# Start-up of the fused attention and expert block reordered: weight, table and gain loads, the output-projection transpose, and the bias and gate preparation interleaved with the first pipeline steps

A Trainium2 kernel in raw Bass, reviewed for correctness before it was run.

## The reference

~~~python
import numpy as np
import jax
import jax.numpy as jnp
def _softmax(x, axis=-1):
    return jax.nn.softmax(x, axis=axis)
def _gelu(x):
    return jax.nn.gelu(x, approximate=True)
def _silu(x):
    return jax.nn.silu(x)
def _sigmoid(x):
    return jax.nn.sigmoid(x)
def _layernorm(x, axis=-1, eps=1e-05):
    m = jnp.mean(x, axis=axis, keepdims=True)
    v = jnp.var(x, axis=axis, keepdims=True)
    return (x - m) / jnp.sqrt(v + eps)
def _scatter_add(tgt, idx, src, axis=0):
    return tgt.at[idx].add(src)
def _segment_sum(src, seg, n):
    return jax.ops.segment_sum(src, seg, n)
kernel_name = 'mk_flamingo_gated_d1_seqx_r8_8a1ce5'
def setup_inputs(seed: int=0):
    np.random.seed(seed)
    _w = jnp.asarray
    def _rec_inputs():
        import jax
        import jax.numpy as jnp
        _rk = jax.random.key(seed)
        x = -0.0002928 + 1 * jax.random.normal(jax.random.fold_in(_rk, 1), (128, 64, 128), jnp.float32)
        _lenS = 64 - jax.random.randint(jax.random.fold_in(_rk, 7), (128,), 0, max(1, 64 // 4) + 1, jnp.int32)
        _lenS2 = 64 - jax.random.randint(jax.random.fold_in(_rk, 8), (128,), 0, max(1, 64 // 4) + 1, jnp.int32)
        _ctx_1024P = jax.random.normal(jax.random.fold_in(_rk, 11), (128, 16, 128), jnp.float32)
        _ctx_1024c = jax.random.dirichlet(jax.random.fold_in(_rk, 511), 0.3 * jnp.ones((16,), jnp.float32), (128, 64))
        _ctx_1024t = jnp.einsum('bsk,bkd->bsd', _ctx_1024c, _ctx_1024P)
        _ctx_1024t = _ctx_1024t * jax.lax.rsqrt(jnp.mean(jnp.square(_ctx_1024t)) + 1e-12) * 0.953939
        ctx_1024 = -1.39393e-06 + 0.999914 * (_ctx_1024t + 0.3 * jax.random.normal(jax.random.fold_in(_rk, 611), (128, 64, 128), jnp.float32))
        _g = jax.random.normal(jax.random.fold_in(_rk, 9001), (2, 1), jnp.float32)
        _g = jnp.sign(_g) * jnp.maximum(jnp.abs(_g), 1.0) + (_g == 0) * 1.0
        g_xattn = _g[0]
        g_ffn = _g[1]
        return (x, ctx_1024, g_xattn, g_ffn)
    x, ctx_1024, g_xattn, g_ffn = _rec_inputs()
    def _L0_xattn_setup():
        import jax, jax.numpy as jnp
        import numpy as np
        D_MODEL = 128
        N_HEADS = 16
        BATCH = 2
        SEQ = 256
        def _rope(x):
            d = x.shape[-1]
            half = d // 2
            seq = x.shape[-2]
            pos = jnp.arange(seq, dtype=jnp.float32)
            theta = 1.0 / 10000.0 ** (2.0 * jnp.arange(half, dtype=jnp.float32) / d)
            ang = pos[:, None] * theta[None, :]
            sin, cos = (jnp.sin(ang), jnp.cos(ang))
            x1 = x[..., 0::2]
            x2 = x[..., 1::2]
            r1 = x1 * cos - x2 * sin
            r2 = x1 * sin + x2 * cos
            return jnp.stack([r1, r2], axis=-1).reshape(x.shape)
        key = jax.random.key(seed)
        ks = jax.random.split(key, 8)
        s = 1.0 / np.sqrt(D_MODEL)
        return {'q': jax.random.normal(ks[0], (BATCH, SEQ, D_MODEL), jnp.float32), 'k': jax.random.normal(ks[1], (BATCH, SEQ, D_MODEL), jnp.float32), 'v': jax.random.normal(ks[2], (BATCH, SEQ, D_MODEL), jnp.float32), 'Wq': jax.random.normal(ks[3], (D_MODEL, D_MODEL), jnp.float32) * s, 'Wk': jax.random.normal(ks[4], (D_MODEL, D_MODEL), jnp.float32) * s, 'Wv': jax.random.normal(ks[5], (D_MODEL, D_MODEL), jnp.float32) * s, 'Wp': jax.random.normal(ks[6], (D_MODEL, D_MODEL), jnp.float32) * s, 'bp': jax.random.normal(ks[7], (D_MODEL,), jnp.float32) * s}
    _L0_xattn_all = _L0_xattn_setup()
    _L0_xattn_in = {k: v for k, v in _L0_xattn_all.items() if k in ('Wq', 'Wk', 'Wv', 'Wp', 'bp')}
    del _L0_xattn_all
    def _L0_ffn_setup():
        import jax, jax.numpy as jnp
        import numpy as np
        NUM_EXPERTS = 8
        TOP_K = 2
        key = jax.random.key(seed)
        ks = jax.random.split(key, 5)
        B, L, E, H, N = (2, 256, 128, 256, NUM_EXPERTS)
        return {'x': jax.random.normal(ks[0], (B, L, E), dtype=jnp.float32), 'gate_kernel': jax.random.normal(ks[1], (E, N), dtype=jnp.float32) / np.sqrt(E), 'w0_kernel': jax.random.normal(ks[2], (N, E, H), dtype=jnp.float32) / np.sqrt(E), 'w1_kernel': jax.random.normal(ks[3], (N, E, H), dtype=jnp.float32) / np.sqrt(E), 'wo_kernel': jax.random.normal(ks[4], (N, H, E), dtype=jnp.float32) / np.sqrt(H)}
    _L0_ffn_all = _L0_ffn_setup()
    _L0_ffn_in = {k: v for k, v in _L0_ffn_all.items() if k in ('gate_kernel', 'w0_kernel', 'w1_kernel', 'wo_kernel')}
    del _L0_ffn_all
    return {'x': x, 'ctx_1024': ctx_1024, 'g_xattn': g_xattn, 'g_ffn': g_ffn, 'L0_xattn_Wq': _L0_xattn_in['Wq'], 'L0_xattn_Wk': _L0_xattn_in['Wk'], 'L0_xattn_Wv': _L0_xattn_in['Wv'], 'L0_xattn_Wp': _L0_xattn_in['Wp'], 'L0_xattn_bp': _L0_xattn_in['bp'], 'L0_ffn_gate_kernel': _L0_ffn_in['gate_kernel'], 'L0_ffn_w0_kernel': _L0_ffn_in['w0_kernel'], 'L0_ffn_w1_kernel': _L0_ffn_in['w1_kernel'], 'L0_ffn_wo_kernel': _L0_ffn_in['wo_kernel']}
def reference(x, ctx_1024, g_xattn, g_ffn, L0_xattn_Wq, L0_xattn_Wk, L0_xattn_Wv, L0_xattn_Wp, L0_xattn_bp, L0_ffn_gate_kernel, L0_ffn_w0_kernel, L0_ffn_w1_kernel, L0_ffn_wo_kernel):
    import jax
    import jax.numpy as jnp
    def _L0_xattn_ref(q, k, v, Wq, Wk, Wv, Wp, bp):
        import jax, jax.numpy as jnp
        import numpy as np
        D_MODEL = 128
        N_HEADS = 16
        BATCH = 2
        SEQ = 256
        def _rope(x):
            d = x.shape[-1]
            half = d // 2
            seq = x.shape[-2]
            pos = jnp.arange(seq, dtype=jnp.float32)
            theta = 1.0 / 10000.0 ** (2.0 * jnp.arange(half, dtype=jnp.float32) / d)
            ang = pos[:, None] * theta[None, :]
            sin, cos = (jnp.sin(ang), jnp.cos(ang))
            x1 = x[..., 0::2]
            x2 = x[..., 1::2]
            r1 = x1 * cos - x2 * sin
            r2 = x1 * sin + x2 * cos
            return jnp.stack([r1, r2], axis=-1).reshape(x.shape)
        h = N_HEADS
        b, s, d = q.shape
        dh = d // h
        qp = q @ Wq.T
        kp = k @ Wk.T
        vp = v @ Wv.T
        kp = _rope(kp)
        vp = _rope(vp)
        qh = qp.reshape(b, s, h, dh).transpose(0, 2, 1, 3)
        kh = kp.reshape(b, s, h, dh).transpose(0, 2, 1, 3)
        vh = vp.reshape(b, s, h, dh).transpose(0, 2, 1, 3)
        scores = jnp.einsum('bhqd,bhkd->bhqk', qh, kh) / jnp.sqrt(jnp.float32(dh))
        weights = jax.nn.softmax(scores, axis=-1)
        ctx = jnp.einsum('bhqk,bhkd->bhqd', weights, vh)
        ctx = ctx.transpose(0, 2, 1, 3).reshape(b, s, d)
        return ctx @ Wp.T + bp
    def _L0_ffn_ref(x, gate_kernel, w0_kernel, w1_kernel, wo_kernel):
        import jax, jax.numpy as jnp
        import numpy as np
        NUM_EXPERTS = 8
        TOP_K = 2
        B, L, E = x.shape
        gate_logits = jnp.einsum('ble,en->bln', x, gate_kernel)
        top_k_weights, top_k_indices = jax.lax.top_k(gate_logits, TOP_K)
        softmax_probs = jax.nn.softmax(top_k_weights.astype(jnp.float32), axis=-1)
        weights = jnp.zeros_like(gate_logits)
        b_idx = jnp.arange(B)[:, None, None]
        l_idx = jnp.arange(L)[:, None]
        weights = weights.at[b_idx, l_idx, top_k_indices].set(softmax_probs)
        layer_w0 = jnp.einsum('ble,neh->blnh', x, w0_kernel)
        layer_w1 = jnp.einsum('ble,neh->blnh', x, w1_kernel)
        layer_mult = jax.nn.silu(layer_w0) * layer_w1
        intermediate = jnp.einsum('blnh,nhe->blne', layer_mult, wo_kernel)
        output = jnp.einsum('blne,bln->ble', intermediate, weights)
        return output
    x = x + jnp.tanh(g_xattn[0]) * _L0_xattn_ref(_layernorm(x, axis=-1), ctx_1024, ctx_1024, L0_xattn_Wq, L0_xattn_Wk, L0_xattn_Wv, L0_xattn_Wp, L0_xattn_bp)
    x = x + jnp.tanh(g_ffn[0]) * _L0_ffn_ref(_layernorm(x, axis=-1), L0_ffn_gate_kernel, L0_ffn_w0_kernel, L0_ffn_w1_kernel, L0_ffn_wo_kernel)
    return x
_drawn_inputs = setup_inputs
def setup_inputs(seed=0):
    import zlib
    import numpy as np
    out = dict(_drawn_inputs(seed))
    spreads = {}
    factors = {}
    for name, (base, spread) in spreads.items():
        noise = np.random.default_rng([zlib.crc32(name.encode()), seed]).standard_normal(out[name].shape)
        drawn = base * np.exp(spread * noise) if base else spread * noise
        out[name] = jnp.asarray(drawn.astype(out[name].dtype))
    for name, factor in factors.items():
        out[name] = (out[name] * factor).astype(out[name].dtype)
    return out
~~~

## The kernel before

This version passed the check below.

Parts that the change does not touch are left out, as marked.

~~~python
from contextlib import ExitStack
import concourse.bass as bass
from concourse import mybir
F32 = mybir.dt.float32
BF16 = mybir.dt.bfloat16
F32R = mybir.dt.float32r
U32 = mybir.dt.uint32
ALU = mybir.AluOpType
ACT = mybir.ActivationFunctionType
AX_X = mybir.AxisListType.X
P = 128
NB, S, D = 128, 64, 128
H, DH = 16, 8
NT = NB * S // P
PAIRS = H // 2
E, HID = 8, 256
ET = 2 * P
CAP = NT * P + ET
SPARE = E
ZROWS = E * CAP + SPARE * ET
ROW = D + 2
EARLY = 3 * NT // 4
NET = 2 * NT * P // ET + E - 1
NFULL = 2 * EARLY * P // ET - (E - 1)
NEARLY = 2 * EARLY * P // ET + (E - 1)
SEG = 3 * E
NOWHERE = 2 * NT * P
EPS = 1e-5
SCALE = float(DH) ** -0.5
VW = 2 * (DH + 1)
VPAD = 64
VROW = (PAIRS - 1) * VW + VPAD
HALF = H // 2 * S
XW = D + E
# ... lines 35 to 62 left out
ATT_PE = Pipeline(NT, behind=0, ahead=5, unroll=8, steady=5, turns=5)
ATT_DVE = Pipeline(NT, behind=2, ahead=4, unroll=8, steady=7, turns=5)
ATT_ACT = Pipeline(NT, behind=6, ahead=1, unroll=8, steady=11, turns=5)
ATT_POOL = Pipeline(NT, behind=4, ahead=5, unroll=8, steady=9, turns=5)
EXPERTS = Pipeline(NET, behind=1, ahead=2, unroll=8, steady=10, turns=5)
CHUNK = 4
NCHUNK, CHUNKS_EARLY = NT // CHUNK, EARLY // CHUNK
COMBINE_AT = NET + 1 - CHUNKS_EARLY
# ... lines 71 to 86 left out
def flamingo_block(nc, A, out):
    with ExitStack() as ctx:
        def sb(name, shape, dt=F32):
            return ctx.enter_context(nc.sbuf_tensor(name, shape, dt))
        def ps(name, banks=1):
            return ctx.enter_context(nc.psum_tensor(name, [P, banks, 512] if banks > 1 else [P, 512], F32))
        def sem(name):
            return ctx.enter_context(nc.semaphore(name))
# ... lines 95 to 154 left out
        allone = sb("allone", [P, P], BF16)
        psH = [ps("psH0", 2), ps("psH1", 2)]
        psX = ps("psX")
        psK = ps("psK")
        psO = ps("psO")
        psG = ps("psG")
        wq_in, weights_in, gains_in, tables_in, gate_in = sem("wq_in"), sem("weights_in"), sem("gains_in"), sem("tables_in"), sem("gate_in")
        experts_in, first_in, tiles_in = sem("experts_in"), sem("first_in"), sem("tiles_in")
        ident_ready, zero_ready, ones_ready = sem("ident_ready"), sem("zero_ready"), sem("ones_ready")
        minus_ready = sem("minus_ready")
        wT_ps, wT_sb, tanh_ready, bias_ready = sem("wT_ps"), sem("wT_sb"), sem("tanh_ready"), sem("bias_ready")
        logit_ps, logit_ready, bpc_in = sem("logit_ps"), sem("logit_ready"), sem("bpc_in")
        st1_done, mv1_done, ve_done, rs_done, nm_done = sem("st1_done"), sem("mv1_done"), sem("ve_done"), sem("rs_done"), sem("nm_done")
        xc_ps, xc_sb = sem("xc_ps"), sem("xc_sb")
        q_ps, kv_ps, q_sb, rope_done = sem("q_ps"), sem("kv_ps"), sem("q_sb"), sem("rope_done")
        v9_done, kT_ps, k_sb = sem("v9_done"), sem("kT_ps"), sem("k_sb")
        s_ps, mx_done = [sem(f"s_ps{h}") for h in range(2)], [sem(f"mx_done{h}") for h in range(2)]
        shift_ps, exp_done = [sem(f"shift_ps{h}") for h in range(2)], [sem(f"exp_done{h}") for h in range(2)]
        p_ps, p_sb = [sem(f"p_ps{h}") for h in range(2)], [sem(f"p_sb{h}") for h in range(2)]
        pv_ps, rden_done, on_done = sem("pv_ps"), sem("rden_done"), sem("on_done")
        oT_ps, oT_sb, attn_ps, x1_done = sem("oT_ps"), sem("oT_sb"), sem("attn_ps"), sem("x1_done")
        st2_done, mv2_done, wq_step, gate_ps, gate_ready, wo_ready = sem("st2_done"), sem("mv2_done"), sem("wq_step"), sem("gate_ps"), sem("gate_ready"), sem("wo_ready")
        zn_done, lg_sb = sem("zn_done"), sem("lg_sb")
        kvr_done, top_done, idf_done = sem("kvr_done"), sem("top_done"), sem("idf_done")
        oh_done, gap_done, gaps_done, egap_done, chosen_done = sem("oh_done"), sem("gap_done"), sem("gaps_done"), sem("egap_done"), sem("chosen_done")
# ... lines 180 to 245 left out
        EARLY_READY, LATE_READY = 11, 20
# ... lines 247 to 249 left out
        with nc.Block() as block:
            @block.sync
            def _(sp):
                def scattered(t):
                    wait_for(sp, ve_done, t, back=-4)
                def load_ready(t):
                    wait_for(sp, tiles_in, t, back=1, per=16)
                    carry(sp)
                    wait_for(sp, xc_ps, t + 1, back=4)
                    wait_for(sp, st1_done, t + 1, back=4)
                def load(t):
                    carry(sp)
                    sp.dma_start(xring[:, t.buf(4):t.buf(4) + 2, :], two(x_d, t)).then_inc(tiles_in, 16)
                    sp.dma_start(cring[:, t.buf(4):t.buf(4) + 2, :], two(c_d, t)).then_inc(tiles_in, 16)
                def keep(t):
                    carry(sp)
                    sp.dma_start(two(xres, t), x1r[:, t.buf(4):t.buf(4) + 2, 0:D]).then_inc(x1_out[t.buf(4) // 2], 16)
                sp.dma_start(xring[:, 0, :], x_d[:, 0, :]).then_inc(first_in, 16)
                sp.dma_start(cring[:, 0, :], c_d[:, 0, :]).then_inc(first_in, 16)
                sp.dma_start(wnat[:, 0, :], A["L0_xattn_Wq"]).then_inc(wq_in, 16)
                sp.dma_start(wnat[:, 1, :], A["L0_xattn_Wk"]).then_inc(weights_in, 16)
                sp.dma_start(gatew[:, :], A["L0_ffn_gate_kernel"]).then_inc(gate_in, 16)
                sp.dma_start(hmask[:, :], A["head_mask"]).then_inc(tables_in, 16)
                sp.dma_start(bp[:, :], A["L0_xattn_bp"].unsqueeze(0).broadcast_to([P, D])).then_inc(tables_in, 16)
                sp.dma_start(bpc[:, :], A["L0_xattn_bp"].unsqueeze(1)).then_inc(bpc_in, 16)
                sp.dma_start(xring[:, 1, :], x_d[:, 1, :]).then_inc(tiles_in, 16)
                sp.dma_start(cring[:, 1, :], c_d[:, 1, :]).then_inc(tiles_in, 16)
                for t in range(2, 8, 2):
                    load_ready(Tile(4, None, t))
                    load(Tile(4, None, t))
                sp.dma_start(w01[:, :, 0, :], A["L0_ffn_w0_kernel"].rearrange("e d h -> d e h")).then_inc(experts_in, 16)
                sp.dma_start(w01[:, :, 1, :], A["L0_ffn_w1_kernel"].rearrange("e d h -> d e h")).then_inc(experts_in, 16)
                for e in range(E):
                    sp.dma_start(wo[:, e, :, :], A["L0_ffn_wo_kernel"][e].rearrange("(k h) d -> h k d", k=2)).then_inc(experts_in, 16)
                sp.wait_ge(e_const, 8)
                for n in range(SPARE):
                    sp.dma_start(lists[E * CAP + n * ET:E * CAP + (n + 1) * ET, :].rearrange("(p h) c -> p h c", h=2), pad[:, :, :]).then_inc(spare_out, 16)
                with sp.Fori(2, NT // 4) as turn:
                    for u in (0, 2):
                        wait_for(sp, x1_done, Tile(4, turn, u - 7))
# ... lines 290 to 349 left out
            def _(pe):
                def places(t):
# ... lines 352 to 354 left out
                    pe.matmul(psG[:, 384:384 + 4 * E], lower[:, :], chosen[:, :, :], start=True, stop=False)
                    pe.matmul(psG[:, 384:384 + 4 * E], allone[:, :], before[:, :, :], start=False, stop=True).then_inc(place_ps, 4)
                def count():
                    pe.matmul(psG[:, 0:E], allone[:, :], before[:, 0, :], start=True, stop=True).then_inc(count_ps, 1)
                def busy(n):
                    for _ in range(n):
                        pe.transpose(psO[:, 256:384], ident[:, :], ident[:, :])
                def attention_step(s):
                    def scores(t, h):
                        for b in range(2):
# ... lines 365 to 400 left out
                    if t := ATT_PE.at(s, 1):
                        wait_for(pe, oT_sb, t)
                        if static(s, -1):
                            pe.wait_ge(logit_ready, 4)
                        pe.matmul(psO[:, 368:368 + XW], xcT[:, t.buf(8), 0:P], idg[:, :], start=True, stop=False)
                        pe.matmul(psO[:, 368:368 + XW], oT[:, t.buf(2), :], wTg[:, :], start=False, stop=True).then_inc(attn_ps, 1)
                    if t := ATT_PE.at(s, 4):
                        if static(s, -3):
                            busy(3)
                        wait_for(pe, xc_sb, t)
                        wait_for(pe, k_sb, t, back=1)
                        pe.matmul(psK[:, 0:2 * D], xcT[:, t.buf(8), P:2 * P], wT[:, 1:3, :], start=True, stop=True).then_inc(kv_ps, 1)
                    if t := ATT_PE.at(s, 5):
                        rows_in(pe, t)
                        wait_for(pe, q_sb, t, back=1)
                        pe.transpose(psX[:, 0:P], xring[:, t.buf(4), :], ident[:, :])
                        pe.transpose(psX[:, P:2 * P], cring[:, t.buf(4), :], ident[:, :]).then_inc(xc_ps, 1)
                    if t := ATT_PE.at(s, 3):
                        wait_for(pe, k_sb, t)
# ... lines 420 to 475 left out
                                last = pe.matmul(psY[t.buf(2)][:, h * D:(h + 1) * D], hm[:, t.buf(2), k, h * P:(h + 1) * P],
                                                 wo[:, bass.ds(e, 1), k, :].squeeze(1), start=(k == 0), stop=(k == 1))
                        last.then_inc(y_ps, 1)
                def experts_step(s):
                    if static(s, EXPERTS.steady - 1):
                        pe.wait_ge(late_table, LATE_READY)
                    first_layer(s)
                    second_layer(s)
                pe.wait_ge(ident_ready, 2)
                busy(12)
                attention_step((None, ATT_PE.first))
                busy(6)
                pe.wait_ge(weights_in, 16 * 3)
                pe.wait_ge(wq_step, 3)
                for n in range(4):
                    last = pe.transpose(psH[0][:, 0, n * D:(n + 1) * D], wnat[:, n, :], ident[:, :])
                last.then_inc(wT_ps, 1)
                pe.wait_ge(gate_in, 16)
                pe.wait_ge(zero_ready, 3)
                pe.matmul(psG[:, 0:E], mean_of[:, :], gatew[:, :], start=True, stop=True).then_inc(gate_ps, 1)
                busy(4)
                pe.wait_ge(wT_sb, 2)
                pe.wait_ge(ones_ready, 1)
                pe.wait_ge(minus_ready, 1)
                pe.wait_ge(route_ready, 5)
                pe.wait_ge(gate_ready, 1)
                pe.wait_ge(bpc_in, 16)
                pe.matmul(psG[:, 2 * E:3 * E], wnat[:, 3, :], gatec[:, :], start=True, stop=True)
                pe.matmul(psG[:, 3 * E:4 * E], bpc[:, 0:1].broadcast_to([P, P]), gatec[:, :], start=True, stop=True).then_inc(logit_ps, 1)
                attention_step((None, ATT_PE.first + 1))
                busy(3)
                ATT_PE.run(pe, attention_step, since=ATT_PE.first + 2, until=NT - 3)
                for n in (exp_done[0], exp_done[1], p_sb[0], p_sb[1], q_sb, k_sb):
                    pe.wait_ge(n, NT)
                first_layer((None, -2))
                attention_step((None, NT - 2))
                first_layer((None, -1))
                attention_step((None, NT - 1))
                first_layer((None, 0))
                pe.wait_ge(wo_ready, E)
                pe.wait_ge(early_table, EARLY_READY)
                for n in (x1_done, oT_sb):
                    pe.wait_ge(n, NT)
                second_layer((None, 0))
                places(Tile(8, None, NT - 1))
                for n in (before_done, place_done):
                    pe.wait_ge(n, NT)
                count()
                EXPERTS.run(pe, experts_step, since=1)
            @block.scalar
            def _(act):
                act.dma_start(wnat[:, 2, :], A["L0_xattn_Wv"]).then_inc(weights_in, 16)
                act.dma_start(wnat[:, 3, :], A["L0_xattn_Wp"]).then_inc(weights_in, 16)
                act.dma_start(gcol[:, 0:1], A["g_xattn"].unsqueeze(0).broadcast_to([P, 1])).then_inc(gains_in, 16)
                act.dma_start(gcol[:, 1:2], A["g_ffn"].unsqueeze(0).broadcast_to([P, 1])).then_inc(gains_in, 16)
                act.dma_start(cosT[:, :], A["rope_cos"]).then_inc(tables_in, 16)
                act.dma_start(sinT[:, :], A["rope_sin"]).then_inc(tables_in, 16)
                def attention_step(s):
                    def exponentials(t, h):
                        nc.scalar.activation(ex[:, t.buf(2), h, :].rearrange("p (g c) -> p g c", g=2), psH[h][:, :, 0:256],
                                             ACT.Exp, scale=rs[:, t.buf(4) // 2, t.buf(2):t.buf(2) + 1]).then_inc(exp_done[h], 1)
                    def probabilities(t, h):
                        nc.scalar.copy(pT[:, t.buf(2), h, :].rearrange("p (g c) -> p g c", g=2),
                                       psH[h][:, :, 256:512]).then_inc(p_sb[h], 1)
                    if (t := ATT_ACT.at(s, -5)) and t.buf(4) == 3:
                        wait_for(act, gaps_done, t)
                        wait_for(act, weight_done, t, back=4)
                        nc.scalar.activation(egap[:, :], gaps[:, :], ACT.Tanh, scale=0.5).then_inc(egap_done, 4)
                    if t := ATT_ACT.at(s, -2):
                        wait_for(act, shift_ps[1], t)
# ... lines 546 to 553 left out
                    if t := ATT_ACT.at(s, 0):
                        wait_for(act, q_ps, t)
                        wait_for(act, s_ps[0], t, back=2)
                        nc.scalar.copy(qT[:, t.buf(2), :], psX[:, 2 * P:3 * P]).then_inc(q_sb, 1)
                    if t := ATT_ACT.at(s, -3):
                        wait_for(act, oT_ps, t)
                        wait_for(act, attn_ps, t, back=2)
                        nc.scalar.copy(oT[:, t.buf(2), :], psO[:, 240:368]).then_inc(oT_sb, 1)
                    if t := ATT_ACT.at(s, -2):
                        wait_for(act, p_ps[1], t)
# ... lines 564 to 586 left out
                    if s[0] is None and EARLY + 3 <= s[1] < EARLY + 3 + E:
                        e = s[1] - (EARLY + 3)
                        if e == 0:
                            act.wait_ge(experts_in, 16 * (2 + E))
                        nc.scalar.activation(wo[:, e, :, :], wo[:, e, :, :], ACT.Copy, scale=tg[:, 1:2]).then_inc(wo_ready, 1)
                    if t := ATT_ACT.at(s, 1):
                        wait_for(act, xc_ps, t)
                        wait_for(act, attn_ps, t, back=8)
                        nc.scalar.copy(xcT[:, t.buf(8), :], psX[:, 0:2 * P]).then_inc(xc_sb, 1)
                def weights(s):
                    if t := EXPERTS.at(s, 2):
                        e = expert(act, t)
                        wait_for(act, b_ps, t, back=2)
                        nc.scalar.copy(wcur[:, t.buf(2), :, :], w01[:, bass.ds(e, 1), :, :].squeeze(1)).then_inc(w_done, 1)
                def silu(s):
                    if t := EXPERTS.at(s, 1):
# ... lines 603 to 612 left out
                        last.then_inc(y_sb, 1)
                def store(k):
                    act.wait_ge(total_done, k + 1)
                    act.dma_start(o_c[:, k, :, :], xr_c[:, k, :, :]).then_inc(out_done, 16)
                def experts_step(s):
                    if static(s, EXPERTS.steady - 3):
                        act.wait_ge(late_table, LATE_READY)
                    weights(s)
                    silu(s)
                    outputs(s)
                    if s[0] is None and s[1] > COMBINE_AT:
                        store(s[1] - COMBINE_AT - 1)
                act.wait_ge(gains_in, 16 * 2)
                nc.scalar.activation(tg[:, :], gcol[:, :], ACT.Tanh).then_inc(tanh_ready, 1)
                attention_step((None, ATT_ACT.first))
                act.wait_ge(wT_ps, 1)
                nc.scalar.copy(wT[:, 0:3, :], psH[0][:, 0, 0:3 * D].rearrange("p (a b) -> p a b", a=3)).then_inc(wT_sb, 1)
                act.wait_ge(tanh_ready, 1)
                nc.scalar.activation(wTg[:, 0:D], psH[0][:, 0, 3 * D:4 * D], ACT.Copy, scale=tg[:, 0:1]).then_inc(wT_sb, 1)
                act.wait_ge(zero_ready, 3)
                act.wait_ge(ones_ready, 1)
                ATT_ACT.run(act, attention_step, since=ATT_ACT.first + 1, until=NT + 1)
                nc.scalar.activation(warm[:, :], tg[:, 0:1], ACT.Silu).then_inc(warm_done, 1)
                act.wait_ge(early_table, EARLY_READY)
                weights((None, -2))
                attention_step((None, NT + 2))
                weights((None, -1))
                attention_step((None, NT + 3))
                silu((None, -1))
                weights((None, 0))
                silu((None, 0))
                attention_step((None, NT + 4))
                outputs((None, 0))
                attention_step((None, NT + 5))
# ... lines 647 to 651 left out
            def _(dve):
                nc.vector.memset(v9[:, :, :, :], 0.0).then_inc(zero_ready, 1)
                nc.vector.memset(mean_of[:, :], 1.0 / D).then_inc(zero_ready, 1)
                nc.vector.memset(mhalf[:, :], -0.5).then_inc(zero_ready, 1)
                dve.wait_ge(zero_ready, 3)
                ones = v9[:, :, :, 0:PAIRS * VW].rearrange("p u b (n w) -> p (u b) n w", w=VW)
                nc.vector.memset(ones[0:S, :, :, DH], 1.0)
                nc.vector.memset(ones[S:P, :, :, VW - 1], 1.0).then_inc(ones_ready, 1)
                dve.wait_ge(wq_in, 16)
                nc.vector.bn_stats(wst[:, :], wnat[:, 0, :]).then_inc(wq_step, 1)
                dve.wait_ge(wq_step, 1)
                nc.vector.bn_aggr(wmv[:, :], wst[:, :]).then_inc(wq_step, 1)
                dve.wait_ge(wq_step, 2)
                nc.vector.tensor_scalar(wnat[:, 0, :], wnat[:, 0, :], wmv[:, 0:1], SCALE, ALU.subtract, ALU.mult).then_inc(wq_step, 1)
                dve.wait_ge(ident_ready, 2)
                nc.vector.tensor_scalar(minus[:, :], ident[:, :], -1.0, None, ALU.mult).then_inc(minus_ready, 1)
                dve.wait_ge(tanh_ready, 1)
                dve.wait_ge(tables_in, 16 * 4)
                nc.vector.tensor_scalar(bpg[:, 0:D], bp[:, :], tg[:, 0:1], None, ALU.mult).then_inc(bias_ready, 1)
                dve.wait_ge(route_ready, 5)
                dve.wait_ge(gate_ps, 1)
                nc.vector.tensor_tensor(gatec[:, :], gatew[:, :], psG[:, 0:E], ALU.subtract).then_inc(gate_ready, 1)
                nc.vector.tensor_copy(idg[:, 0:D], ident[:, :]).then_inc(logit_ready, 1)
                dve.wait_ge(gate_ready, 1)
                nc.vector.tensor_copy(idg[:, D:XW], gatec[:, :]).then_inc(logit_ready, 1)
                dve.wait_ge(logit_ps, 1)
                nc.vector.tensor_scalar(wTg[:, D:XW], psG[:, 2 * E:3 * E], tg[:, 0:1], None, ALU.mult).then_inc(logit_ready, 1)
                nc.vector.tensor_scalar(bpg[:, D:XW], psG[:, 3 * E:4 * E], tg[:, 0:1], None, ALU.mult).then_inc(logit_ready, 1)
                dve.wait_ge(bias_ready, 1)
                dve.wait_ge(logit_ready, 4)
                def first_table(n):
                    if n == 0:
                        dve.wait_ge(count_ps, 1)
                        nc.vector.tensor_scalar(early[:, 0, :], psG[:, 0:E], 0.0, None, ALU.add).then_inc(early_table, 1)
                        dve.wait_ge(early_table, 1)
                        nc.vector.tensor_scalar(early[:, 1, :], early[:, 0, :], ET.bit_length() - 1, None, ALU.logical_shift_right).then_inc(early_table, 1)
                    if n == 1:
                        dve.wait_ge(early_table, 2)
                        nc.vector.tensor_copy(seg_len[:, 0:E], early[:, 1, :]).then_inc(early_table, 1)
                        dve.wait_ge(early_table, 3)
                        nc.vector.tensor_scalar(early_jump[:, :], seg_len[:, 0:E], -float(ET), float(CAP), ALU.mult, ALU.add).then_inc(early_table, 1)
                        nc.vector.tensor_tensor_scan(early_end[:, :], seg_len[:, 0:E], zeros[:, 0:E], 0.0, ALU.add, ALU.add).then_inc(early_table, 1)
                    if n == 4:
                        dve.wait_ge(early_table, 5)
                        nc.vector.tensor_tensor(early_past[:, :, :], early_end[:, :].unsqueeze(1).broadcast_to([P, NFULL, E]),
                                                tile_no[:, 0:NFULL].unsqueeze(2).broadcast_to([P, NFULL, E]), ALU.is_le).then_inc(early_table, 1)
                    if n == 5:
                        dve.wait_ge(early_table, 6)
                        nc.vector.tensor_reduce(tfl[:, 0, 0:NFULL], early_past[:, :, :], AX_X, ALU.add).then_inc(early_table, 1)
                        nc.vector.tensor_tensor(early_hop[:, :, :], early_past[:, :, :],
                                                early_jump[:, :].unsqueeze(1).broadcast_to([P, NFULL, E]), ALU.mult).then_inc(early_table, 1)
                    if n == 6:
                        dve.wait_ge(early_table, 8)
# ... lines 705 to 708 left out
                def second_table(n):
                    late = NET - NFULL
                    if n == 0:
                        dve.wait_ge(count_ps, 2)
                        nc.vector.tensor_copy(cnt[:, :], psG[:, 0:E]).then_inc(late_table, 1)
                        dve.wait_ge(late_table, 1)
                        nc.vector.tensor_tensor(padrow[:, :], cnt[:, :], base[:, :], ALU.add).then_inc(late_table, 1)
                        nc.vector.tensor_scalar(ntu[:, 0, :], cnt[:, :], float(ET - 1), None, ALU.add).then_inc(late_table, 1)
                    if n == 1:
# ... lines 718 to 721 left out
                        dve.wait_ge(late_table, 5)
                        nc.vector.tensor_tensor(left[:, :], ntf[:, :], seg_len[:, 0:E], ALU.subtract).then_inc(late_table, 1)
                    if n == 2:
                        dve.wait_ge(late_table, 6)
                        nc.vector.tensor_scalar(seg_len[:, E:2 * E], left[:, :], 1.0, None, ALU.min).then_inc(late_table, 1)
                        dve.wait_ge(late_table, 7)
                        nc.vector.tensor_tensor(seg_len[:, 2 * E:SEG], left[:, :], seg_len[:, E:2 * E], ALU.subtract).then_inc(late_table, 1)
                        nc.vector.scalar_tensor_tensor(out=seg_row[:, E:2 * E], in0=seg_len[:, 0:E], scalar=float(ET), in1=seg_row[:, 0:E],
                                                       op0=ALU.mult, op1=ALU.add).then_inc(late_table, 1)
                    if n == 3:
                        dve.wait_ge(late_table, 9)
                        nc.vector.scalar_tensor_tensor(out=seg_row[:, 2 * E:SEG], in0=seg_len[:, E:2 * E], scalar=float(ET), in1=seg_row[:, E:2 * E],
                                                       op0=ALU.mult, op1=ALU.add).then_inc(late_table, 1)
                        nc.vector.tensor_tensor_scan(seg_end[:, :], seg_len[:, :], zeros[:, :], 0.0, ALU.add, ALU.add).then_inc(late_table, 1)
                        dve.wait_ge(late_table, 10)
                        nc.vector.tensor_tensor(seg_step[:, :], seg_row[:, 1:SEG + 1], seg_row[:, 0:SEG], ALU.subtract).then_inc(late_table, 1)
                        dve.wait_ge(late_table, 12)
                        nc.vector.scalar_tensor_tensor(out=jump[:, :], in0=seg_len[:, :], scalar=-float(ET), in1=seg_step[:, :],
                                                       op0=ALU.mult, op1=ALU.add).then_inc(late_table, 1)
                    if n == 4:
                        dve.wait_ge(late_table, 13)
                        nc.vector.tensor_tensor(past[:, :, :], seg_end[:, :].unsqueeze(1).broadcast_to([P, late, SEG]),
                                                tile_no[:, NFULL:NET].unsqueeze(2).broadcast_to([P, late, SEG]), ALU.is_le).then_inc(late_table, 1)
                    if n == 5:
                        dve.wait_ge(late_table, 14)
                        nc.vector.tensor_tensor(hop[:, 0, :, :], past[:, :, :], expert_step[:, :].unsqueeze(1).broadcast_to([P, late, SEG]),
                                                ALU.mult).then_inc(late_table, 1)
                        nc.vector.tensor_tensor(hop[:, 1, :, :], past[:, :, :], jump[:, :].unsqueeze(1).broadcast_to([P, late, SEG]),
                                                ALU.mult).then_inc(late_table, 1)
                    if n == 6:
                        dve.wait_ge(late_table, 16)
                        nc.vector.tensor_reduce(tfl[:, 0, NFULL:NET], hop[:, 0, :, :], AX_X, ALU.add).then_inc(late_table, 1)
                        nc.vector.tensor_reduce(tfl[:, 1, NFULL:NET], hop[:, 1, :, :], AX_X, ALU.add).then_inc(late_table, 1)
                    if n == 7:
                        dve.wait_ge(late_table, 18)
                        nc.vector.tensor_scalar(table[:, 0, NFULL:NET], tfl[:, 0, NFULL:NET], float(E - 1), None, ALU.min).then_inc(late_table, 1)
                        nc.vector.tensor_tensor(table[:, 1, NFULL:NET], tfl[:, 1, NFULL:NET], first_row[:, NFULL:NET], ALU.add).then_inc(late_table, 1)
                def attention_step(s):
                    def maxima(h):
                        nc.vector.tensor_reduce(mx[:, 8 * h:8 * h + 8].rearrange("p (g n) -> p g n", g=2),
                                                psH[h][:, :, 0:256].rearrange("p g (n k) -> p g n k", k=S),
                                                AX_X, ALU.max).then_inc(mx_done[h], 1)
                    if (t := ATT_DVE.at(s, -2)) and t.buf(4) == 3:
                        wait_for(dve, egap_done, t)
                        wait_for(dve, place_done, t)
                        nc.vector.tensor_tensor(hit[:, :, :, :], oh[:, :, :, :],
                                                place[:, :, :].unsqueeze(2).broadcast_to([P, 4, 2, E]), ALU.mult).then_inc(hit_done, 4)
                        for i in (3, 2, 1, 0):
                            wait_slot(dve, row_out, t + -i, 32, back=4)
# ... lines 771 to 802 left out
                    if (t := ATT_DVE.at(s, -2)) and t.buf(2):
# ... lines 804 to 806 left out
                        nc.vector.scalar_tensor_tensor(out=nmr[:, b, :], in0=mv[:, b, 2:4, 0], scalar=-1.0,
                                                       in1=rs[:, b, 2:4], op0=ALU.mult, op1=ALU.mult).then_inc(nm_done, 2)
                    if t := ATT_DVE.at(s, -1):
                        wait_for(dve, top_done, t)
                        carry(dve)
                        nc.vector.max_index(idx[:, t.buf(4), :], top[:, t.buf(4), :], x1r[:, t.buf(4), D:XW]).then_inc(lg_sb, 1)
                    if (t := ATT_DVE.at(s, -1)) and t.buf(4) == 3:
                        wait_for(dve, gaps_done, t, back=4)
                        nc.vector.tensor_tensor(gap[:, :], top[:, :, 1], top[:, :, 0], ALU.subtract).then_inc(gap_done, 4)
                        wait_for(dve, lg_sb, t)
                        nc.vector.tensor_copy(idf[:, :, :], idx[:, :, 0:2]).then_inc(idf_done, 4)
                        wait_for(dve, idf_done, t)
                        nc.vector.tensor_tensor(oh[:, :, :, :], iot[:, :].unsqueeze(1).unsqueeze(1).broadcast_to([P, 4, 2, E]),
                                                idf[:, :, :].unsqueeze(3).broadcast_to([P, 4, 2, E]), ALU.is_equal).then_inc(oh_done, 4)
                        wait_for(dve, oh_done, t)
                        wait_for(dve, before_done, t, back=4)
                        nc.vector.tensor_tensor(chosen[:, :, :], oh[:, :, 0, :], oh[:, :, 1, :], ALU.add).then_inc(chosen_done, 4)
                    if t := ATT_DVE.at(s, 0):
                        wait_for(dve, attn_ps, t)
                        wait_for(dve, zn_done, t, back=4)
                        wait_slot(dve, [x1_out[i // 2] for i in range(4)], t, 16, back=4)
                        nc.vector.tensor_tensor(x1r[:, t.buf(4), :], psO[:, 368:368 + XW], bpg[:, :], ALU.add).then_inc(x1_done, 1)
                    if t := ATT_DVE.at(s, 3):
                        wait_for(dve, kv_ps, t)
# ... lines 831 to 836 left out
                        nc.vector.tensor_tensor(ropB[:, t.buf(2), :].rearrange("p (a f o) -> p a f o", a=2, o=2),
                                                swapped, sn, ALU.mult).then_inc(rope_done, 1)
                    if t := ATT_DVE.at(s, 2):
                        wait_for(dve, s_ps[1], t)
# ... lines 841 to 849 left out
                    if (t := ATT_DVE.at(s, -1)) and t.buf(4) == 3:
                        wait_for(dve, place_ps, t)
                        nc.vector.tensor_tensor(place[:, :, :], psG[:, 384:384 + 4 * E].rearrange("p (u e) -> p u e", u=4),
                                                base[:, :].unsqueeze(1).broadcast_to([P, 4, E]), ALU.add).then_inc(place_done, 4)
                    if s[0] is None and s[1] >= EARLY + 2:
                        first_table(s[1] - (EARLY + 2))
# ... lines 856 to 859 left out
                    if t := ATT_DVE.at(s, 1):
# ... lines 861 to 865 left out
                        nc.vector.tensor_tensor(on[:, t.buf(2), :].rearrange("p (h w) -> p h w", w=DH), o[:, :, 0:DH],
                                                rden[:, :].unsqueeze(2).broadcast_to([P, H, DH]), ALU.mult).then_inc(on_done, 1)
                def inputs(s):
                    if t := EXPERTS.at(s, 2):
# ... lines 870 to 872 left out
                def products(s):
                    if t := EXPERTS.at(s, 1):
# ... lines 875 to 877 left out
                        nc.vector.tensor_tensor(hm[:, t.buf(2), :, :].rearrange("p k t -> p (k t)"), psB[t.buf(2)][:, :], hs[:, t.buf(2), :],
                                                ALU.mult).then_inc(h_done, 1)
                def combine(k):
                    dve.wait_ge(y_in[k % 4], 16 * (k // 4 + 1))
                    ya, yb = yy[:, k % 4, :, 0, :], yy[:, k % 4, :, 1, :]
                    nc.vector.tensor_tensor(ya, ya, yb, ALU.add).then_inc(sum_done, 1)
                    dve.wait_ge(sum_done, k + 1)
                    nc.vector.tensor_tensor(xr_c[:, k, :, :], xr_c[:, k, :, :], ya, ALU.add).then_inc(total_done, 1)
                def experts_step(s):
                    if s[0] is None:
                        second_table(s[1])
                    inputs(s)
                    products(s)
                    if s[0] is None and s[1] >= COMBINE_AT:
                        if s[1] == COMBINE_AT:
                            for n in x1_out:
                                dve.wait_ge(n, 16 * (NT // 4))
                        combine(s[1] - COMBINE_AT)
                ATT_DVE.run(dve, attention_step, until=NT - 2)
                inputs((None, -2))
                attention_step((None, NT - 1))
                inputs((None, -1))
                attention_step((None, NT))
                attention_step((None, NT + 1))
                products((None, 0))
                second_table(0)
                EXPERTS.run(dve, experts_step, since=1)
                for k in range(CHUNKS_EARLY, NCHUNK):
                    combine(k)
            @block.gpsimd
            def _(pool):
                nc.gpsimd.memset(ident[:, :], 0.0).then_inc(ident_ready, 1)
                pool.wait_ge(ident_ready, 1)
                nc.gpsimd.affine_select(out=ident[:, :], in_=ident[:, :], compare_op=ALU.not_equal, fill=1.0, base=0,
# ... lines 912 to 936 left out
                nc.gpsimd.iota(pad[:, :, D:D + 1].bitcast(U32), pattern=[[0, 2], [0, 1]], base=NOWHERE, channel_multiplier=0).then_inc(e_const, 1)
                def attention_step(s):
                    if (t := ATT_POOL.at(s, -1)) and t.buf(4) == 3:
                        wait_for(pool, place_ps, t)
# ... lines 941 to 971 left out
                    if (t := ATT_POOL.at(s, 0)) and t.buf(4) == 3:
# ... lines 973 to 975 left out
                        nc.gpsimd.tensor_tensor(gaps[:, :].rearrange("p (b i) -> p b i", b=2), gap[:, :].rearrange("p (b i) -> p b i", b=2),
                                                rs[:, :, 2:4], ALU.mult).then_inc(gaps_done, 4)
                    if t := ATT_POOL.at(s, 4):
                        wait_for(pool, rope_done, t)
# ... lines 980 to 1000 left out
_INS = ["x", "ctx_1024", "g_xattn", "g_ffn", "L0_xattn_Wq", "L0_xattn_Wk", "L0_xattn_Wv", "L0_xattn_Wp", "L0_xattn_bp",
        "L0_ffn_gate_kernel", "L0_ffn_w0_kernel", "L0_ffn_w1_kernel", "L0_ffn_wo_kernel"]
def shape_constants():
# ... lines 1004 to 1010 left out
    return {"rope_cos": np.tile(cos2, (P // S, 1)).astype(np.float32), "rope_sin": np.tile(sin2, (P // S, 1)).astype(np.float32),
            "head_mask": mask.astype(np.float32)}
def kernel(**inputs):
# ... lines 1014 to 1019 left out
    for name, a in [(n, inputs[n]) for n in _INS] + list(shape_constants().items()):
        a = _np.ascontiguousarray(a)
        arrays[f"in_{name}_dram"] = a
        args[name] = nc.dram_tensor(f"in_{name}_dram", a.shape, _mybir.dt.from_np(a.dtype), kind="ExternalInput").ap()
    args["lists"] = nc.dram_tensor("lists", (ZROWS, ROW), F32, kind="Internal").ap()
    args["results"] = nc.dram_tensor("results", (2 * NT * P, D), F32, kind="Internal").ap()
    out = nc.dram_tensor("out_0_dram", (NB, S, D), F32, kind="ExternalOutput").ap()
# ... lines 1027 to 1030 left out
~~~

## The change

The change shortens the prologue, so that the first attention tiles start once Wq, Wk and Wv are transposed instead of after all the gate, bias and output-projection preparation. Loads are reissued in the order in which they are needed, with new semaphores `wp_in`, `turns_in` and `wp_ps`. Wp is transposed later, into spare columns of `psG`, and scaled into `wTg` by ScalarE after its third step. VectorE's preparation is split into `bias()` and `logits()`, which run between its early steps, ahead of the first use of `bpg`, `idg` and `wTg`.

~~~diff
--- before.py
+++ after.py
@@ -163,8 +163,9 @@
         ident_ready, zero_ready, ones_ready = sem("ident_ready"), sem("zero_ready"), sem("ones_ready")
         minus_ready = sem("minus_ready")
         wT_ps, wT_sb, tanh_ready, bias_ready = sem("wT_ps"), sem("wT_sb"), sem("tanh_ready"), sem("bias_ready")
         logit_ps, logit_ready, bpc_in = sem("logit_ps"), sem("logit_ready"), sem("bpc_in")
+        wp_in, turns_in, wp_ps = sem("wp_in"), sem("turns_in"), sem("wp_ps")
         st1_done, mv1_done, ve_done, rs_done, nm_done = sem("st1_done"), sem("mv1_done"), sem("ve_done"), sem("rs_done"), sem("nm_done")
         xc_ps, xc_sb = sem("xc_ps"), sem("xc_sb")
         q_ps, kv_ps, q_sb, rope_done = sem("q_ps"), sem("kv_ps"), sem("q_sb"), sem("rope_done")
         v9_done, kT_ps, k_sb = sem("v9_done"), sem("kT_ps"), sem("k_sb")
@@ -263,18 +264,21 @@
                     sp.dma_start(cring[:, t.buf(4):t.buf(4) + 2, :], two(c_d, t)).then_inc(tiles_in, 16)
                 def keep(t):
                     carry(sp)
                     sp.dma_start(two(xres, t), x1r[:, t.buf(4):t.buf(4) + 2, 0:D]).then_inc(x1_out[t.buf(4) // 2], 16)
+                sp.dma_start(wnat[:, 0, :], A["L0_xattn_Wq"]).then_inc(wq_in, 16)
                 sp.dma_start(xring[:, 0, :], x_d[:, 0, :]).then_inc(first_in, 16)
                 sp.dma_start(cring[:, 0, :], c_d[:, 0, :]).then_inc(first_in, 16)
-                sp.dma_start(wnat[:, 0, :], A["L0_xattn_Wq"]).then_inc(wq_in, 16)
-                sp.dma_start(wnat[:, 1, :], A["L0_xattn_Wk"]).then_inc(weights_in, 16)
-                sp.dma_start(gatew[:, :], A["L0_ffn_gate_kernel"]).then_inc(gate_in, 16)
-                sp.dma_start(hmask[:, :], A["head_mask"]).then_inc(tables_in, 16)
-                sp.dma_start(bp[:, :], A["L0_xattn_bp"].unsqueeze(0).broadcast_to([P, D])).then_inc(tables_in, 16)
-                sp.dma_start(bpc[:, :], A["L0_xattn_bp"].unsqueeze(1)).then_inc(bpc_in, 16)
+                sp.dma_start(cosT[:, :], A["rope_cos"]).then_inc(turns_in, 16)
+                sp.dma_start(sinT[:, :], A["rope_sin"]).then_inc(turns_in, 16)
                 sp.dma_start(xring[:, 1, :], x_d[:, 1, :]).then_inc(tiles_in, 16)
                 sp.dma_start(cring[:, 1, :], c_d[:, 1, :]).then_inc(tiles_in, 16)
+                sp.dma_start(hmask[:, :], A["head_mask"]).then_inc(tables_in, 16)
+                sp.dma_start(gatew[:, :], A["L0_ffn_gate_kernel"]).then_inc(gate_in, 16)
+                sp.dma_start(gcol[:, 0:1], A["g_xattn"].unsqueeze(0).broadcast_to([P, 1])).then_inc(gains_in, 16)
+                sp.dma_start(gcol[:, 1:2], A["g_ffn"].unsqueeze(0).broadcast_to([P, 1])).then_inc(gains_in, 16)
+                sp.dma_start(bp[:, :], A["L0_xattn_bp"].unsqueeze(0).broadcast_to([P, D])).then_inc(bpc_in, 16)
+                sp.dma_start(bpc[:, :], A["L0_xattn_bp"].unsqueeze(1)).then_inc(bpc_in, 16)
                 for t in range(2, 8, 2):
                     load_ready(Tile(4, None, t))
                     load(Tile(4, None, t))
                 sp.dma_start(w01[:, :, 0, :], A["L0_ffn_w0_kernel"].rearrange("e d h -> d e h")).then_inc(experts_in, 16)
@@ -484,28 +488,32 @@
                 pe.wait_ge(ident_ready, 2)
                 busy(12)
                 attention_step((None, ATT_PE.first))
                 busy(6)
-                pe.wait_ge(weights_in, 16 * 3)
+                pe.wait_ge(weights_in, 16 * 2)
                 pe.wait_ge(wq_step, 3)
-                for n in range(4):
+                for n in range(3):
                     last = pe.transpose(psH[0][:, 0, n * D:(n + 1) * D], wnat[:, n, :], ident[:, :])
                 last.then_inc(wT_ps, 1)
+                busy(4)
+                pe.wait_ge(wT_sb, 1)
+                attention_step((None, ATT_PE.first + 1))
+                pe.wait_ge(wp_in, 16)
+                pe.transpose(psG[:, 2 * P:3 * P], wnat[:, 3, :], ident[:, :]).then_inc(wp_ps, 1)
                 pe.wait_ge(gate_in, 16)
                 pe.wait_ge(zero_ready, 3)
                 pe.matmul(psG[:, 0:E], mean_of[:, :], gatew[:, :], start=True, stop=True).then_inc(gate_ps, 1)
-                busy(4)
-                pe.wait_ge(wT_sb, 2)
                 pe.wait_ge(ones_ready, 1)
                 pe.wait_ge(minus_ready, 1)
                 pe.wait_ge(route_ready, 5)
+                attention_step((None, ATT_PE.first + 2))
+                attention_step((None, ATT_PE.first + 3))
                 pe.wait_ge(gate_ready, 1)
-                pe.wait_ge(bpc_in, 16)
+                pe.wait_ge(wT_sb, 2)
+                pe.wait_ge(bpc_in, 16 * 2)
                 pe.matmul(psG[:, 2 * E:3 * E], wnat[:, 3, :], gatec[:, :], start=True, stop=True)
                 pe.matmul(psG[:, 3 * E:4 * E], bpc[:, 0:1].broadcast_to([P, P]), gatec[:, :], start=True, stop=True).then_inc(logit_ps, 1)
-                attention_step((None, ATT_PE.first + 1))
-                busy(3)
-                ATT_PE.run(pe, attention_step, since=ATT_PE.first + 2, until=NT - 3)
+                ATT_PE.run(pe, attention_step, since=ATT_PE.first + 4, until=NT - 3)
                 for n in (exp_done[0], exp_done[1], p_sb[0], p_sb[1], q_sb, k_sb):
                     pe.wait_ge(n, NT)
                 first_layer((None, -2))
                 attention_step((None, NT - 2))
@@ -523,14 +531,11 @@
                 count()
                 EXPERTS.run(pe, experts_step, since=1)
             @block.scalar
             def _(act):
+                act.dma_start(wnat[:, 1, :], A["L0_xattn_Wk"]).then_inc(weights_in, 16)
                 act.dma_start(wnat[:, 2, :], A["L0_xattn_Wv"]).then_inc(weights_in, 16)
-                act.dma_start(wnat[:, 3, :], A["L0_xattn_Wp"]).then_inc(weights_in, 16)
-                act.dma_start(gcol[:, 0:1], A["g_xattn"].unsqueeze(0).broadcast_to([P, 1])).then_inc(gains_in, 16)
-                act.dma_start(gcol[:, 1:2], A["g_ffn"].unsqueeze(0).broadcast_to([P, 1])).then_inc(gains_in, 16)
-                act.dma_start(cosT[:, :], A["rope_cos"]).then_inc(tables_in, 16)
-                act.dma_start(sinT[:, :], A["rope_sin"]).then_inc(tables_in, 16)
+                act.dma_start(wnat[:, 3, :], A["L0_xattn_Wp"]).then_inc(wp_in, 16)
                 def attention_step(s):
                     def exponentials(t, h):
                         nc.scalar.activation(ex[:, t.buf(2), h, :].rearrange("p (g c) -> p g c", g=2), psH[h][:, :, 0:256],
                                              ACT.Exp, scale=rs[:, t.buf(4) // 2, t.buf(2):t.buf(2) + 1]).then_inc(exp_done[h], 1)
@@ -621,18 +626,21 @@
                     silu(s)
                     outputs(s)
                     if s[0] is None and s[1] > COMBINE_AT:
                         store(s[1] - COMBINE_AT - 1)
+                attention_step((None, ATT_ACT.first))
+                act.wait_ge(wT_ps, 1)
+                nc.scalar.copy(wT[:, :, :], psH[0][:, 0, 0:3 * D].rearrange("p (a b) -> p a b", a=3)).then_inc(wT_sb, 1)
+                act.wait_ge(zero_ready, 3)
+                act.wait_ge(ones_ready, 1)
+                for t in range(ATT_ACT.first + 1, ATT_ACT.first + 3):
+                    attention_step((None, t))
                 act.wait_ge(gains_in, 16 * 2)
                 nc.scalar.activation(tg[:, :], gcol[:, :], ACT.Tanh).then_inc(tanh_ready, 1)
-                attention_step((None, ATT_ACT.first))
-                act.wait_ge(wT_ps, 1)
-                nc.scalar.copy(wT[:, 0:3, :], psH[0][:, 0, 0:3 * D].rearrange("p (a b) -> p a b", a=3)).then_inc(wT_sb, 1)
+                act.wait_ge(wp_ps, 1)
                 act.wait_ge(tanh_ready, 1)
-                nc.scalar.activation(wTg[:, 0:D], psH[0][:, 0, 3 * D:4 * D], ACT.Copy, scale=tg[:, 0:1]).then_inc(wT_sb, 1)
-                act.wait_ge(zero_ready, 3)
-                act.wait_ge(ones_ready, 1)
-                ATT_ACT.run(act, attention_step, since=ATT_ACT.first + 1, until=NT + 1)
+                nc.scalar.activation(wTg[:, 0:D], psG[:, 2 * P:3 * P], ACT.Copy, scale=tg[:, 0:1]).then_inc(wT_sb, 1)
+                ATT_ACT.run(act, attention_step, since=ATT_ACT.first + 3, until=NT + 1)
                 nc.scalar.activation(warm[:, :], tg[:, 0:1], ACT.Silu).then_inc(warm_done, 1)
                 act.wait_ge(early_table, EARLY_READY)
                 weights((None, -2))
                 attention_step((None, NT + 2))
@@ -664,22 +672,24 @@
                 dve.wait_ge(wq_step, 2)
                 nc.vector.tensor_scalar(wnat[:, 0, :], wnat[:, 0, :], wmv[:, 0:1], SCALE, ALU.subtract, ALU.mult).then_inc(wq_step, 1)
                 dve.wait_ge(ident_ready, 2)
                 nc.vector.tensor_scalar(minus[:, :], ident[:, :], -1.0, None, ALU.mult).then_inc(minus_ready, 1)
-                dve.wait_ge(tanh_ready, 1)
-                dve.wait_ge(tables_in, 16 * 4)
-                nc.vector.tensor_scalar(bpg[:, 0:D], bp[:, :], tg[:, 0:1], None, ALU.mult).then_inc(bias_ready, 1)
                 dve.wait_ge(route_ready, 5)
-                dve.wait_ge(gate_ps, 1)
-                nc.vector.tensor_tensor(gatec[:, :], gatew[:, :], psG[:, 0:E], ALU.subtract).then_inc(gate_ready, 1)
-                nc.vector.tensor_copy(idg[:, 0:D], ident[:, :]).then_inc(logit_ready, 1)
-                dve.wait_ge(gate_ready, 1)
-                nc.vector.tensor_copy(idg[:, D:XW], gatec[:, :]).then_inc(logit_ready, 1)
-                dve.wait_ge(logit_ps, 1)
-                nc.vector.tensor_scalar(wTg[:, D:XW], psG[:, 2 * E:3 * E], tg[:, 0:1], None, ALU.mult).then_inc(logit_ready, 1)
-                nc.vector.tensor_scalar(bpg[:, D:XW], psG[:, 3 * E:4 * E], tg[:, 0:1], None, ALU.mult).then_inc(logit_ready, 1)
-                dve.wait_ge(bias_ready, 1)
-                dve.wait_ge(logit_ready, 4)
+                def bias():
+                    dve.wait_ge(tanh_ready, 1)
+                    dve.wait_ge(bpc_in, 16 * 2)
+                    nc.vector.tensor_scalar(bpg[:, 0:D], bp[:, :], tg[:, 0:1], None, ALU.mult).then_inc(bias_ready, 1)
+                    dve.wait_ge(gate_ps, 1)
+                    nc.vector.tensor_tensor(gatec[:, :], gatew[:, :], psG[:, 0:E], ALU.subtract).then_inc(gate_ready, 1)
+                    nc.vector.tensor_copy(idg[:, 0:D], ident[:, :]).then_inc(logit_ready, 1)
+                    dve.wait_ge(gate_ready, 1)
+                    nc.vector.tensor_copy(idg[:, D:XW], gatec[:, :]).then_inc(logit_ready, 1)
+                def logits():
+                    dve.wait_ge(logit_ps, 1)
+                    nc.vector.tensor_scalar(wTg[:, D:XW], psG[:, 2 * E:3 * E], tg[:, 0:1], None, ALU.mult).then_inc(logit_ready, 1)
+                    nc.vector.tensor_scalar(bpg[:, D:XW], psG[:, 3 * E:4 * E], tg[:, 0:1], None, ALU.mult).then_inc(logit_ready, 1)
+                    dve.wait_ge(bias_ready, 1)
+                    dve.wait_ge(logit_ready, 4)
                 def first_table(n):
                     if n == 0:
                         dve.wait_ge(count_ps, 1)
                         nc.vector.tensor_scalar(early[:, 0, :], psG[:, 0:E], 0.0, None, ALU.add).then_inc(early_table, 1)
@@ -892,9 +902,17 @@
                         if s[1] == COMBINE_AT:
                             for n in x1_out:
                                 dve.wait_ge(n, 16 * (NT // 4))
                         combine(s[1] - COMBINE_AT)
-                ATT_DVE.run(dve, attention_step, until=NT - 2)
+                attention_step((None, ATT_DVE.first))
+                dve.wait_ge(turns_in, 16 * 2)
+                attention_step((None, ATT_DVE.first + 1))
+                dve.wait_ge(tables_in, 16)
+                attention_step((None, ATT_DVE.first + 2))
+                bias()
+                attention_step((None, ATT_DVE.first + 3))
+                logits()
+                ATT_DVE.run(dve, attention_step, since=ATT_DVE.first + 4, until=NT - 2)
                 inputs((None, -2))
                 attention_step((None, NT - 1))
                 inputs((None, -1))
                 attention_step((None, NT))
~~~

## The check

The check is the build for the chip, then a run in the instruction-level simulator with its race detector on. The run must end, and the outputs must be finite and agree with the reference within bounds. The ways it can end:

A. it passes
B. a data race: two accesses to the same memory (SBUF, PSUM or DRAM) that nothing orders, a PSUM bank conflict among them
C. a semaphore race: a wait that different increments can meet, or an increment or clear that is not ordered with a wait and can change what the wait sees
D. deadlock or hang: instructions wait on each other for ever, whether the build finds the cycle, the simulator stops, or the run times out
E. NaN or inf turns up in an output or on the way
F. wrong values: finite, but they differ from the reference by more than the check allows
G. a read of memory that was never written or still holds another tile's data, or an access out of bounds
H. the build refuses the kernel: no space, an operand or instruction that the hardware rules do not allow, or a check of the builder such as low-precision accumulation
I. the chip stops the program with an error

## The review, before the run

**DMA counts.** Every wait asks for the full total of its semaphore:
- `weights_in` has two loads and a wait for 32.
- `wp_in` has one load and a wait for 16.
- `turns_in` has two loads and a wait for 32.
- `tables_in` now has only `hmask`, and its wait is 16.
- `bpc_in` has `bp` and `bpc`, and both waiters ask for 32.
- `gains_in` stays at 32.

No partial count can release a reader. `tiles_in` still holds 32 after tile 1, as `load_ready` expects. The new loads on the sync queue precede its first wait.

**wT and wTg.** ScalarE increments `wT_sb` twice, in program order. The wait for 1 covers the copy of `wT` and the reuse of `psH[0]`. The wait for 2 precedes the logit matmuls and step -1, the first use of `wTg`. The two halves of `wTg` are disjoint, and `logit_ready` 4 guards the half VectorE writes.

**Progress.** The first steps are -5 on TensorE, -4 on VectorE and -1 on ScalarE.
- `bias()` needs `tanh_ready`. That follows ScalarE step 1, which needs `xc_ps` 3 from TensorE step -3.
- TensorE waits for `gate_ready` only after step -2.
- `logits()` follows VectorE step -1. TensorE asks for `logit_ready` 4 only at `static(s, -1)`, just before the first projection.

No cycle appears in the visible lines.

**Tables.** `cosT` and `sinT` are awaited before VectorE step -3, the first rope. `hmask` is awaited before step -2. That is right if the masked copy of k belongs to stage 2 of the VectorE step, which is not shown. `bpg` is first read at step 0, after `logits()`.

**psG, TensorE against the readers.**
- The Wp transpose writes columns 256:384 and the mean matmul writes 0:8.
- ScalarE reads 256:384 after its step 1, so after `xc_ps` 3. In TensorE order that is later than both writes.
- The logit matmuls wait for `gate_ready` and `wT_sb` 2, so both reads have ended by then.
- The mean matmul's `start=True` clears written bits and leaves the transposed data in place.

**psG, reader against reader.** This place deserves the least trust. Before the change, the visible code had only VectorE reading `psG`; ScalarE took Wp from `psH[0]`. Now two engines read that one 2 KiB bank on all 128 partitions:
- ScalarE: `nc.scalar.activation(wTg[:, 0:D], psG[:, 2 * P:3 * P], ...)`, after `wp_ps` 1 and `tanh_ready` 1.
- VectorE: `nc.vector.tensor_tensor(gatec[:, :], gatew[:, :], psG[:, 0:E], ALU.subtract)`, after `tanh_ready` 1, `bpc_in` 32 and `gate_ps` 1.

The same Tanh can release both. VectorE has one 128-column `bpg` instruction in between, while ScalarE's read covers 128 columns. VectorE does not wait for `wT_sb` 2, and ScalarE does not wait for `gate_ready`. Both signals go to TensorE, which orders only later writes. Nothing therefore orders the two reads.

Disjoint columns do not help. The Trainium skill's PSUM page says that two engines on one bank and quadrant collide even when both read, and that colliding readers can get wrong data. A detector that applies the bank rule to every pair of engines reports this. One that wants a write in each pair lets it pass. A `dve.wait_ge(wT_sb, 2)` before the subtraction would close it without a cycle, because ScalarE's read needs nothing from `bias()`.

**Smaller doubts.** `wT[:, :, :]` must have exactly three planes to match the `3 * D` source. An unseen wait for `tables_in` at 64 would hang. Moving Tanh after the copies does not alter the numerics.

A 38, B 47, C 1, D 5, E 1, F 2, G 3, H 2, I 1.

Forecast: B

## The result

The version failed with a data race.

~~~text
PsumBankConflict: PSUM bank conflict (core 0): DVE READ(psG) and the earlier Activation READ(psG) both use PSUM bank 7, partitions 0-31, and nothing orders them: the earlier instruction is Activation instruction #15 and engine DVE is only synchronized with Activation instructions through #14. Two engines may not access one 2048-byte PSUM bank within the same 32-partition quadrant at the same time, reads included and whether or not their bytes overlap (here partitions 0-127 on Activation and 0-127 on DVE): the bank is one single-ported RAM per partition and the hardware does not arbitrate. On trn2 the NEFF runs to completion and NRT reports TRAINIUM_NC_ERROR_TYPE_PSUM_COLLISION (NRT_EXEC_COMPLETED_WITH_ERR, code 1004), a colliding read can return corrupted data and a colliding Activation or DVE write is mostly dropped; measured for every pairing of a PE write, an Activation read or write and a DVE read or write in one block, clean across quadrants and across banks. Order the two with a semaphore wait, or put them on different banks. (neuron-cc's scheduler fences such pairs, in a pass concourse does not run; Tile serializes the accesses to each PSUM bank.)
Prior Instruction I-5095 : ACT Activation wait:S[tanh_ready]>=1 out=[dt.float32@wTg_set:[[136, 128], [1, 128]]] in=[dt.float32@psG_set+256:[[512, 128], [1, 128]], 0, dt.float32@tg_set:[[2, 128], [1, 1]], 0] func=ActivationFunctionType.Copy  update:S[wT_sb]++1
Current Instruction I-7241 : DVE TensorTensor wait:S[gate_ps]>=1 out=[dt.float32@gatec_set:[[8, 128], [1, 8]]] in=[dt.float32@gatew_set:[[8, 128], [1, 8]], dt.float32@psG_set:[[512, 128], [1, 8]]] op=AluOpType.subtract  update:S[gate_ready]++1
~~~

## The repair

A later version passed the same check. Against the failing version:

~~~diff
--- before.py
+++ after.py
@@ -673,18 +673,19 @@
                 nc.vector.tensor_scalar(wnat[:, 0, :], wnat[:, 0, :], wmv[:, 0:1], SCALE, ALU.subtract, ALU.mult).then_inc(wq_step, 1)
                 dve.wait_ge(ident_ready, 2)
                 nc.vector.tensor_scalar(minus[:, :], ident[:, :], -1.0, None, ALU.mult).then_inc(minus_ready, 1)
                 dve.wait_ge(route_ready, 5)
                 def bias():
                     dve.wait_ge(tanh_ready, 1)
                     dve.wait_ge(bpc_in, 16 * 2)
                     nc.vector.tensor_scalar(bpg[:, 0:D], bp[:, :], tg[:, 0:1], None, ALU.mult).then_inc(bias_ready, 1)
                     dve.wait_ge(gate_ps, 1)
+                    dve.wait_ge(wT_sb, 2)
                     nc.vector.tensor_tensor(gatec[:, :], gatew[:, :], psG[:, 0:E], ALU.subtract).then_inc(gate_ready, 1)
                     nc.vector.tensor_copy(idg[:, 0:D], ident[:, :]).then_inc(logit_ready, 1)
                     dve.wait_ge(gate_ready, 1)
                     nc.vector.tensor_copy(idg[:, D:XW], gatec[:, :]).then_inc(logit_ready, 1)
                 def logits():
                     dve.wait_ge(logit_ps, 1)
                     nc.vector.tensor_scalar(wTg[:, D:XW], psG[:, 2 * E:3 * E], tg[:, 0:1], None, ALU.mult).then_inc(logit_ready, 1)
                     nc.vector.tensor_scalar(bpg[:, D:XW], psG[:, 3 * E:4 * E], tg[:, 0:1], None, ALU.mult).then_inc(logit_ready, 1)
                     dve.wait_ge(bias_ready, 1)
~~~

## Why

**The two reads.** The change puts the transposed Wp in a new place. It used to sit in `psH[0][:, 0, 3 * D:4 * D]`, and TensorE now writes it with `pe.transpose(psG[:, 2 * P:3 * P], wnat[:, 3, :], ident[:, :])`. ScalarE therefore evacuates it from `psG`:

`nc.scalar.activation(wTg[:, 0:D], psG[:, 2 * P:3 * P], ACT.Copy, scale=tg[:, 0:1])`

VectorE already read the gate's column means from the same tensor:

`nc.vector.tensor_tensor(gatec[:, :], gatew[:, :], psG[:, 0:E], ALU.subtract)`

`psG` is 512 fp32 columns, one 2 KiB bank. Columns 256 to 383 and 0 to 7 do not overlap, but they share bank 7 on partitions 0 to 127. The tool names these two instructions, I-5095 and I-7241.

**Why nothing orders them.** ScalarE's read waits for `wp_ps` and `tanh_ready`. VectorE's subtraction comes after waits for `tanh_ready`, `bpc_in` and `gate_ps`. Of these, only `tanh_ready` is raised by ScalarE, by the Tanh that stands just before its read in code order. (`gate_ps` comes from TensorE after its waits for `wT_sb` 1 and, in step -4, `q_sb` 1, so through it VectorE learns only of ScalarE work before the Tanh.)

VectorE thus knows that the Tanh is done and nothing later on ScalarE. That agrees with "only synchronized with Activation instructions through #14", where the read is #15. The read does signal its end, through the second `wT_sb` increment, but in the printed lines of the failing version only TensorE waits for `wT_sb`. In the other direction `gate_ready` also goes to TensorE, and no printed ScalarE line waits for it. Each reader is ordered against TensorE's writes, and neither against the other.

**The repair.** It adds one line, `dve.wait_ge(wT_sb, 2)`, before the subtraction. The count reaches 2 only when the `wTg` activation finishes, because ScalarE runs the copy of `wT` (the first increment) earlier in its program. VectorE's read therefore starts after ScalarE's has ended.

This is a cure and does not merely silence the check: it is a real order between the two accesses. It closes no cycle. ScalarE's read needs `wp_ps`, `tanh_ready` and its own earlier steps, none of which needs anything that `bias()` produces. The later version passed.

**Lines that have nothing to do with it.** The reissued loads, `turns_in`, `wp_in`, the new `tables_in` and `bpc_in` counts, and the full-width copy of `wT` stand unchanged in the passing version. `logits()` also reads `psG`, but after `logit_ps`, which TensorE raises only after waiting for `wT_sb` at 2. That read was already ordered.

**Not settled.** The message shows that no order exists. It does not show that the two reads overlapped in simulated time, or that any value was wrong. The instruction numbering was not counted out, so taking #14 as the Tanh is a reading that fits. Moving the Wp transpose to a bank that VectorE does not read at that point would also separate the two (not run).

## On a chip

Yes, if the two reads overlap in time. The Trainium skill's PSUM page reports that a ScalarE read and a VectorE read on one bank and quadrant raise `PSUM_COLLISION` (status 1004) even on disjoint columns, and that colliding reads mostly return wrong data, which here would enter `wTg` or `gatec`. Whether they would overlap depends on timing that no run above shows.

## The review in hindsight

The review was right in both letter and place. The deciding step was to treat `psG` as a bank with several readers and compare those readers with each other, after first checking each against TensorE. It listed the waits before each read, saw that "The same Tanh can release both", and noted that VectorE does not wait for `wT_sb` 2 and ScalarE does not wait for `gate_ready`. It also closed the escape by columns: "Disjoint columns do not help."

The line it proposed, `dve.wait_ge(wT_sb, 2)` before the subtraction, is the line the repair added.

Its main open point was whether the detector would count two reads as a conflict ("One that wants a write in each pair lets it pass"); 38 stayed on A. The tool's text, "reads included", settles that. The smaller doubts, the plane count of `wT` and an unseen wait for `tables_in` at 64, did not come true: the passing version keeps those lines.

## What to carry to other kernels

When a change moves a matmul or transpose result into spare columns of a PSUM tensor already in use, list every engine that reads or writes that bank and, for each pair of accesses on different engines, look for a wait that holds one until the other has completed. Unordered reads by two engines on disjoint columns of one bank and quadrant still conflict. Ordering each reader against TensorE's writes does not by itself order the readers against each other. A shared earlier signal, such as one instruction that releases both, does not order the accesses after it against each other.
